# A change to a kernel

A Trainium2 kernel in raw Bass. Each change is traced through the code before it is run; then its result is given, and at the end why.

## The inputs

From the reference program:

~~~python
kernel_name = 'mk_adaln_d1_jaxref_r8_867e32'
_drawn_inputs = setup_inputs
def setup_inputs(seed: int=0):
    np.random.seed(seed)
    _w = jnp.asarray
    def _L0_attn_setup():
        import jax, jax.numpy as jnp
        import numpy as np
        import math
        D_MODEL = 128
        NUM_HEADS = 16
        D_K = D_MODEL // NUM_HEADS
        B, S = (2, 256)
        def _linear_weight(key, out_f, in_f):
            return jax.random.normal(key, (out_f, in_f), jnp.float32) * math.sqrt(2.0 / in_f)
        key = jax.random.key(seed)
        ks = jax.random.split(key, 5)
        x = jax.random.normal(ks[0], (B, S, D_MODEL), jnp.float32)
        return {'x': x, 'Wq': _linear_weight(ks[1], D_MODEL, D_MODEL), 'bq': jnp.zeros((D_MODEL,), jnp.float32), 'Wk': _linear_weight(ks[2], D_MODEL, D_MODEL), 'bk': jnp.zeros((D_MODEL,), jnp.float32), 'Wv': _linear_weight(ks[3], D_MODEL, D_MODEL), 'bv': jnp.zeros((D_MODEL,), jnp.float32), 'Wo': _linear_weight(ks[4], D_MODEL, D_MODEL), 'bo': jnp.zeros((D_MODEL,), jnp.float32)}
    _L0_attn_in = _L0_attn_setup()
    def _L0_ffn_setup():
        import jax, jax.numpy as jnp
        import numpy as np
        B, T, E = (2, 256, 128)
        NEXP, TOPK, INTER = (8, 2, 176)
        key = jax.random.key(seed)
        ks = jax.random.split(key, 5)
        s = 0.02
        return {'x': jax.random.normal(ks[0], (B, T, E), dtype=jnp.float32), 'gate_w': jax.random.normal(ks[1], (NEXP, E), dtype=jnp.float32) * s, 'wg': jax.random.normal(ks[2], (NEXP, INTER, E), dtype=jnp.float32) * s, 'wu': jax.random.normal(ks[3], (NEXP, INTER, E), dtype=jnp.float32) * s, 'wd': jax.random.normal(ks[4], (NEXP, E, INTER), dtype=jnp.float32) * s}
    _L0_ffn_in = _L0_ffn_setup()
    _L0_c = _w((lambda *s: np.random.randn(*s).astype(np.float32) * 0.05)(16, 128))
    _L0_wmod = _w((lambda *s: np.random.randn(*s).astype(np.float32) * 0.05)(128, 6 * 128) * 128 ** (-0.5))
    _d = {'L0_attn_x': _L0_attn_in['x'], 'L0_attn_Wq': _L0_attn_in['Wq'], 'L0_attn_bq': _L0_attn_in['bq'], 'L0_attn_Wk': _L0_attn_in['Wk'], 'L0_attn_bk': _L0_attn_in['bk'], 'L0_attn_Wv': _L0_attn_in['Wv'], 'L0_attn_bv': _L0_attn_in['bv'], 'L0_attn_Wo': _L0_attn_in['Wo'], 'L0_attn_bo': _L0_attn_in['bo'], 'L0_ffn_gate_w': _L0_ffn_in['gate_w'], 'L0_ffn_wg': _L0_ffn_in['wg'], 'L0_ffn_wu': _L0_ffn_in['wu'], 'L0_ffn_wd': _L0_ffn_in['wd'], 'L0_c': _L0_c, 'L0_wmod': _L0_wmod}
    _x0 = _d['L0_attn_x']
    _d['L0_attn_x'] = jax.random.normal(jax.random.fold_in(jax.random.key(seed), 1), (16, 512, 128), dtype=_x0.dtype)
    del _x0
    return _d
def setup_inputs(seed=0):
    import zlib
    import numpy as np
    out = dict(_drawn_inputs(seed))
    spreads = {'L0_attn_bq': (0.0, 0.687),
     'L0_attn_bk': (0.0, 0.8),
     'L0_attn_bv': (0.0, 0.1),
     'L0_attn_bo': (0.0, 0.327)}
    factors = {'L0_ffn_gate_w': 8.0, 'L0_ffn_wg': 8.0, 'L0_ffn_wu': 8.0, 'L0_ffn_wd': 8.0}
    for name, (base, spread) in spreads.items():
        noise = np.random.default_rng([zlib.crc32(name.encode()), seed]).standard_normal(out[name].shape)
        drawn = base * np.exp(spread * noise) if base else spread * noise
        out[name] = jnp.asarray(drawn.astype(out[name].dtype))
    for name, factor in factors.items():
        out[name] = (out[name] * factor).astype(out[name].dtype)
    return out
~~~

## The kernel

This version passes the check below. Parts that the changes do not touch are left out, as marked.

~~~python
import math
from contextlib import ExitStack
import concourse.bass as bass
import numpy as np
from concourse import mybir
F32 = mybir.dt.float32
BF16 = mybir.dt.bfloat16
I32 = mybir.dt.int32
U32 = mybir.dt.uint32
ALU = mybir.AluOpType
ACT = mybir.ActivationFunctionType
AX = mybir.AxisListType
P = 128
NB, S, D = 16, 512, 128
NH, DK = 16, 8
NE, INTER = 8, 176
QT = S // P
# ... lines 18 to 20 left out
HALF = INTER // 2
EPS = 1e-5
SCALE = 1.0 / math.sqrt(DK)
PAIRS = NH // 2
GROUP = 4
NG = NH // GROUP
NS = NB * NG
# ... lines 28 to 30 left out
VW = 32
# ... lines 32 to 34 left out
PV_BANK, MISC_BANK = 6, 7
XT_BANK, GU_BANK, HT_BANK, Y_BANK = 0, 1, 3, 4
AREAS = 3
STEPS = NH * QT // 2
FILLS = 2 * STEPS
AHEAD_STEPS = 16
SBB = 8
NSB = NB // SBB
FULL = SBB * QT
REGION = FULL + 1
REGIONS = NE + 1
TILES = 2 * SBB * QT + NE
X_ROWS = NSB * REGIONS * REGION * P
XW = D + 2
BLANKS = 2 * NSB * NE
Y_ROWS = 2 * NB * S + BLANKS * P
NTILE = NSB * TILES
PAIR = 2 * TILES // SBB
NPAIR = NTILE // PAIR
SLOTS = 18
AHEAD = 8
LAG = SBB // 2
PADDED = -(-PAIR // 4) * 4
ROW_C, ROW_S, ROW_KEEP, ROW_AT, ROW_BASE, ROW_G = (sum((D, D, 1, 1, NE)[:i]) for i in range(6))
ROW_N = ROW_G + D
# ... lines 60 to 68 stand in the diff
    if d is None:
        return f(n)
    assert f(n + 4) - f(n + 2) == f(n + 2) - f(n)
    return d * (f(n + 2) - f(n)) + f(n)
def wait(eng, sem, f, n, d):
    v = lin(f, n, d)
    if not isinstance(v, int) or v > 0:
        eng.wait_ge(sem, v)
def batch_of(n, d):
    return n if d is None else d * 2 + n
def area_of(i):
    return 1 if i == FILLS - 1 else i % AREAS
def area_taken(b, i):
    n, j = b, i
    while n >= -2:
        n, j = (n, j - 1) if j else (n - 1, FILLS - 1)
        if area_of(j) != area_of(i):
            continue
        step, exps = n * STEPS + j // 2, j % 2
        first = 0 if exps else -AHEAD_STEPS
        if first <= step < NB * STEPS - (0 if exps else AHEAD_STEPS):
            return exps, step - first + 1
    return None, 0
def along(eng, sem, f, q, d):
# ... lines 93 to 105 stand in the diff
        step = ("o", s - 2, NS)
    else:
        step = {3: ("v", b + 1, NB), 6: ("oT", b - 1, NB), 7: ("y", b - 1, NB), 10: ("x1", b - 1, NB),
                11: ("hT", b + 2, NB), 14: ("q", b + 2, NB), 15: ("k", b + 2, NB)}.get(k)
    return step[:2] if step and 0 <= step[1] < step[2] else None
# ... lines 111 to 117 stand in the diff
    with ExitStack() as ctx:
        def sb(name, shape, dt=F32):
            return ctx.enter_context(nc.sbuf_tensor(name, shape, dt))
        def sem(name):
            return ctx.enter_context(nc.semaphore(name))
        q_parts_d = nc.dram_tensor("q_parts_d", [NB, TERMS, P, S], BF16, kind="Internal").ap()
        k_parts_d = nc.dram_tensor("k_parts_d", [NB, TERMS, P, S], BF16, kind="Internal").ap()
        prm_d = nc.dram_tensor("prm_d", [NB, P, PRM], F32, kind="Internal").ap()
        row_d = nc.dram_tensor("row_d", [NB, ROW_N], F32, kind="Internal").ap()
        xs_d = nc.dram_tensor("xs_d", [X_ROWS, XW], F32, kind="Internal").ap()
        ys_d = nc.dram_tensor("ys_d", [Y_ROWS, D], F32, kind="Internal").ap()
        x1_d = nc.dram_tensor("x1_d", [NB, S, D], F32, kind="Internal").ap()
        ident = sb("ident", [P, P])
        identb = sb("identb", [P, P], BF16)
        tri = sb("tri", [P, P])
        ones = sb("ones", [P, P])
        blank = sb("blank", [P, XW - 1 + BLANKS])
        place = sb("place", [P, 2 * QT + BLANKS])
        maps = sb("maps", [1, MAP_N])
        rank = sb("rank", [P, QT, NE])
        w_t = sb("w_t", [P, 4, D])
        wqT, wkT, wvT, woT = (w_t[:, i, :] for i in range(4))
# ... lines 140 to 155 left out
        probs = sb("probs", [P, 2, GROUP, QT * S])
        x_all = probs[:, 0, :, :].rearrange("p a (t d) -> p (a t) d", d=D)
        ffn_nat = probs[:, 1, 0:3, 0:HID]
        ones_rows = probs[0:2, 1, 3, 0:S // 2].bitcast(BF16)
        wmod_s = probs[:, 1, 3, S // 2:S // 2 + 6 * D]
        mod_r = probs[0:NB, 1, 3, S // 2 + 6 * D:S // 2 + 9 * D].rearrange("p (a d) -> p a d", d=D)
        w_nat = probs[:, 1, 0, HID:HID + 4 * D].rearrange("p (a d) -> p a d", d=D)
        st6 = probs[:, 1, 1, HID:HID + 6 * NT].rearrange("p (t k) -> p t k", k=6)
        rs4 = probs[:, 1, 1, HID + 6 * NT:HID + 10 * NT].rearrange("p (a t) -> p a t", t=NT)
        gtmp_r = probs[0:NB, 1, 2, HID:HID + 3 * D].rearrange("p (a d) -> p a d", d=D)
        q_st = [sb(f"q_st{i}", [P, PAIRS, S], BF16) for i in range(2)]
        k_st = [sb(f"k_st{i}", [P, PAIRS, S], BF16) for i in range(2)]
        v_aug = [sb(f"v_aug{i}", [P, QT, NH, VW]) for i in range(2)]
# ... lines 169 to 179 left out
        shift = [sb(f"shift{i}", [P, 2, 2 * 2 * QT], BF16) for i in range(2)]
        shift_t = [sb(f"shift_t{i}", [4 * 2 * QT, P], BF16) for i in range(2)]
        o_aug = [sb(f"o_aug{i}", [P, S]) for i in range(2)]
        o_rs = sb("o_rs", [P, QT, GROUP])
        o_n = sb("o_n", [P, QT, NH, DK])
# ... lines 185 to 199 left out
        before = sb("before", [P, 2, NE])
# ... lines 201 to 211 left out
        part = parts(probs[:, :, :, :].rearrange("p a b s -> p (a b s)"))
# ... lines 213 to 231 left out
        count = part(NE)[0:1]
# ... lines 233 to 241 left out
        ps = ctx.enter_context(nc.psum_tensor("ps", [P, 8, S], F32))
        misc = ps[:, MISC_BANK, :]
# ... lines 244 to 261 left out
        misc_drained = sem("misc_drained")
# ... lines 263 to 272 left out
        exps_done = sem("exps_done")
        pv_ready = sem("pv_ready")
        pv_taken = sem("pv_taken")
# ... lines 276 to 312 left out
        at = misc_order()
# ... lines 314 to 321 left out
        MAP_AT = COUNT_AT[1] - 1
# ... lines 323 to 337 left out
        def _(sp):
# ... lines 339 to 375 left out
            def load_x_a(n, d):
                wait(sp, misc_drained, lambda n: at["hT", n - 1] + 1 if n > 1 else 0, n, d)
# ... lines 378 to 380 left out
            def load_x_r(n, d):
                wait(sp, misc_drained, lambda n: at["x1", n - 1] + 1 if n else 0, n, d)
# ... lines 383 to 385 left out
            def stack_shift(b, g, d):
                wait(sp, misc_drained, lambda b: at["shift", NG * b + g] + 1, b, d)
# ... lines 388 to 409 left out
            def store_x1(n, d):
                wait(sp, misc_drained, lambda n: at["x1", n] + 1, n, d)
# ... lines 412 to 517 left out
            STORE_X1_AT = divmod(LATE.index((NB, 10)) + 2, PAIR)
# ... lines 519 to 558 left out
        def _(pe):
            def setup_bank(i):
                if i >= 2:
                    pe.wait_ge(setup_drained, i - 1)
                return ps[:, i % 2, :]
            pe.wait_ge(consts_loaded, 16 * N_CONSTS)
            bank = setup_bank(SETUP_W)
            for i in range(4):
                mm = pe.transpose(bank[:, P * i:P * (i + 1)], w_nat[:, i, :], ident[:, :])
            mm.then_inc(setup_filled, 1)
# ... lines 569 to 576 left out
            for i in range(3):
                mm = pe.matmul(bank[:, NB * i:NB * (i + 1)], wmod_s[:, D * i:D * (i + 1)], c_t[:, :], start=True, stop=True)
            mm.then_inc(setup_filled, 1)
            def ffn_weights():
# ... lines 581 to 583 left out
                for i, (w, c0, n, width) in enumerate(FFN_GROUPS):
                    bank = setup_bank(SETUP_FFN + i)
                    for m in range(n):
                        mm = pe.transpose(bank[0:width, P * m:P * (m + 1)],
                                          ffn_nat[:, w, width * (c0 + m):width * (c0 + m + 1)], ident[:, :])
                    mm.then_inc(setup_filled, 1)
            pe.wait_ge(setup_drained, SETUP_MOD + 1)
            def misc_step(kind, n, g, d):
                key = (lambda n: (kind, NG * n + g)) if kind in ("shift", "o") else (lambda n: (kind, n))
                wait(pe, misc_drained, lambda n: at[key(n)], n, d)
                if kind == "hT":
                    wait(pe, xn_ready, lambda n: n + 1, n, d)
                    for t in range(QT):
                        mm = pe.transpose(misc[:, P * t:P * (t + 1)], x_n[:, t, :], ident[:, :])
                elif kind == "q":
                    mm = pe.matmul(misc, wqT, h_t[:, :], start=True, stop=True)
                elif kind == "k":
                    mm = pe.matmul(misc, wkT, h_t[:, :], start=True, stop=True)
                elif kind == "v":
                    for t in range(QT):
                        mm = pe.matmul(misc[:, P * t:P * (t + 1)], h_t[:, P * t:P * (t + 1)], wvT,
                                       start=True, stop=True)
                elif kind == "shift":
                    wait(pe, shift_ready, lambda n: NG * n + g + 1, n, d)
                    mm = pe.transpose(misc_bf[0:8 * QT, 0:P],
                                      shift[g % 2][:, :, :].rearrange("p i r -> p (i r)"), identb[:, :])
                elif kind == "o":
                    wait(pe, pv_taken, lambda n: NG * n + g + 1, n, d)
                    for t in range(QT):
                        mm = pe.transpose(misc[:, P * t:P * (t + 1)], o_aug[g % 2][:, P * t:P * (t + 1)], ident[:, :])
                elif kind == "oT":
                    for t in range(QT):
                        mm = pe.transpose(misc[:, P * t:P * (t + 1)],
                                          o_n[:, t, :, :].rearrange("p h e -> p (h e)"), ident[:, :])
                elif kind == "y":
                    mm = pe.matmul(misc, woT, o_t[:, :], start=True, stop=True)
                elif kind == "x1":
                    for t in range(QT):
                        mm = pe.transpose(misc[:, P * t:P * (t + 1)], z[:, P * t:P * (t + 1)], ident[:, :])
                elif kind == "h2T":
                    wait(pe, h2_ready, lambda n: n + 1, n, d)
                    for t in range(QT):
                        mm = pe.transpose(misc[:, P * t:P * (t + 1)], h2[n % 2][:, 0, t, 0:D], ident[:, :])
                elif kind == "score":
                    for t in range(QT):
                        mm = pe.matmul(misc[:, NE * t:NE * (t + 1)], h2_t[:, P * t:P * (t + 1)], gw_t[:, :],
                                       start=True, stop=True)
                elif kind == "count":
                    pe.wait_ge(map_step, 1)
                    mm = pe.matmul(misc[0:1, 0:NE], ones[:, 0:1], counts, start=True, stop=True)
                elif kind == "where":
                    wait(pe, route_step, lambda n: ROUTE_STEPS * n + 13, n, d)
                    either = route[:, 7, :, :]
                    pe.matmul(misc[:, 0:QT * NE], tri[:, :], either.rearrange("p t e -> p (t e)"), start=True, stop=False)
                    for t in range(QT - 1):
                        pe.matmul(misc[:, NE * (t + 1):QT * NE], ones[:, :],
                                  either[:, t:t + 1, :].to_broadcast([P, QT - 1 - t, NE]), start=False, stop=False)
# ... lines 641 to 648 stand in the diff
                        misc_step(kind, n // NG, n % NG, d)
                    else:
                        misc_step(kind, n, 0, d)
            def free_area(b, i, d):
                exps, _ = area_taken(b, i)
                if exps is not None:
                    wait(pe, exps_done if exps else maxes_done, lambda b: area_taken(b, i)[1], b, d)
            def slot(b, k, d=None):
                    g, hh = divmod(k, GROUP)
                    s = NG * b + g
                    exps, looks = 0 <= s < NS, 0 <= s + 2 < NS
                    j, js, bs = 2 * g + hh // 2, (2 * g + hh // 2 + GROUP) % PAIRS, b + (g + 2) // NG
                    for half in range(2):
                        t, step = 2 * (hh % 2) + half, 2 * k + half
                        if looks:
                            if k == 8 and half == 0:
                                wait(pe, stack_ready, lambda b: 16 * STACK_DMAS * (b + 2), b, d)
                            free_area(b, 2 * step, d)
                            for side in range(2):
                                rows = slice(SIDE * side, SIDE * side + SHIFT)
# ... lines 669 to 674 stand in the diff
                            free_area(b, 2 * step + 1, d)
                            for side in range(2):
                                rows = slice(SIDE * side, SIDE * side + SHIFT + 2)
# ... lines 678 to 698 stand in the diff
            def count_tokens(i):
                pe.wait_ge(map_step, MAP_STEPS * i + 1)
                pe.matmul(misc[0:1, 0:NE], ones[:, 0:1], counts, start=True, stop=True).then_inc(counts_summed, 1)
            misc_step("hT", 0, 0, None)
            misc_step("q", 0, 0, None)
            misc_step("k", 0, 0, None)
            ffn_weights()
            pe.wait_ge(setup_drained, N_SETUP)
            pe.wait_ge(fills_done, 6)
            pe.wait_ge(more_loaded, 16 * N_MORE)
            for b in range(-1, FIRST):
                batch(b)
            with pe.Fori(0, LOOP) as d:
                batch(FIRST, d)
                batch(FIRST + 1, d)
            for b in range(FIRST + 2 * LOOP, NB - 1):
                batch(b)
            batch(NB - 1)
            for k in range(GROUP):
                slot(NB, k)
            pe.wait_ge(map_step, MAP_STEPS)
            pe.wait_ge(exps_done, STEPS * NB)
            def turn_rows(m, q, d):
                along(pe, x_loaded[m % SLOTS], lambda q: 16 * ((PAIR * q + m) // SLOTS + 1), q, d)
                along(pe, xt_taken, lambda q: PAIR * q + m, q, d)
                pe.transpose(ps[:, XT_BANK, 0:P], x_in[m % SLOTS][:, 0:D], ident[:, :]).then_inc(xt_ready, 1)
            def up(m, q, d, e):
                along(pe, xt_taken, lambda q: PAIR * q + m + 1, q, d)
                along(pe, hid_ready, lambda q: PAIR * q + m - 1, q, d)
                for i, w in enumerate((wg_t, wu_t)):
                    mm = pe.matmul(ps[:, GU_BANK + m % 2, INTER * i:INTER * (i + 1)], x_t[m % 2],
                                   w[:, :, :].rearrange("p c h -> p (c h)")[:, bass.ds(e * INTER, INTER)],
                                   start=True, stop=True)
                mm.then_inc(gu_ready, 1)
            def turn_hidden(m, q, d):
                along(pe, hid_ready, lambda q: PAIR * q + m + 1, q, d)
                along(pe, hidt_taken, lambda q: PAIR * q + m, q, d)
                for i in range(2):
                    mm = pe.transpose(ps[0:HALF, HT_BANK, P * i:P * (i + 1)], hid[m % 2][:, HALF * i:HALF * (i + 1)],
                                      ident[:, :])
                mm.then_inc(hidt_ready, 1)
            def down(m, q, d, e):
                along(pe, hidt_taken, lambda q: PAIR * q + m + 1, q, d)
                along(pe, y_taken, lambda q: PAIR * q + m - 1, q, d)
                for i in range(2):
                    mm = pe.matmul(ps[:, Y_BANK + m % 2, 0:D], hid_t[m % 2][:, P * i:P * (i + 1)],
                                   wd_t[:, bass.ds(e * 2 + i, 1), :].rearrange("p a d -> p (a d)"),
                                   start=(i == 0), stop=(i == 1))
                mm.then_inc(y_ready, 1)
            def pair(q, d=None):
                experts = {}
                def read_experts(m, back=0):
                    place_q = slice(q - back, q - back + 1) if d is None else bass.ds(d + (q - back), 1)
                    experts.update(zip(range(m - back * PAIR, min(m + 4, PAIR) - back * PAIR), nc.values_load_multi_w_load_instructions(
                        tile_expert[:, place_q, m:m + 4].rearrange("p q m -> p (q m)"),
                        engines=[mybir.EngineType.PE], min_val=0, max_val=NE - 1,
                        skip_runtime_bounds_check_because="a count of at most NE experts, limited to NE - 1")[1]))
                if PAIR * q < NTILE:
                    read_experts(0)
                for m in range(PAIR):
# ... lines 759 to 772 left out
                    if i < len(LATE):
                        slot(*LATE[i])
                    elif i == len(LATE):
# ... lines 776 to 787 left out
        def _(act):
# ... lines 789 to 793 left out
            bank = ps[:, SETUP_W % 2, :]
# ... lines 795 to 799 left out
            bank = ps[:, SETUP_GC % 2, :]
# ... lines 801 to 805 left out
            act.copy(mod[:, :, :].rearrange("p a b -> p (a b)"), ps[:, SETUP_MOD % 2, 0:3 * NB]).then_inc(setup_drained, 1)
            def ffn_weights():
                act.wait_ge(setup_filled, SETUP_MOD2 + 1)
                act.copy(mod_r[:, :, :].rearrange("p a d -> p (a d)"), ps[0:NB, SETUP_MOD2 % 2, 0:3 * D]).then_inc(setup_drained, 1)
                for i, (w, c0, n, width) in enumerate(FFN_GROUPS):
                    act.wait_ge(setup_filled, SETUP_FFN + i + 1)
                    act.copy((wg_t, wu_t, wd_t)[w][:, c0:c0 + n, :].rearrange("p k d -> p (k d)"),
                             ps[0:width, (SETUP_FFN + i) % 2, 0:P * n]).then_inc(setup_drained, 1)
            def prm_of(n):
                return prm_a if n else prm[:, 0, :]
            def normalise(n, d, tiles):
# ... lines 817 to 819 left out
                elif tiles[0] == 0:
                    wait(act, xa_loaded, lambda n: 32 * n, n, d)
                    wait(act, misc_filled, lambda n: at["hT", n - 1] + 1 if n else 0, n, d)
# ... lines 823 to 826 left out
                    ins.then_inc(xn_ready, 1)
            def misc_drain(kind, n, d):
                wait(act, misc_filled, lambda n: at[kind, n] + 1, n, d)
                if kind == "hT":
                    ins = act.activation(h_t[:, :], misc, ACT.Identity, scale=prm_of(n)[:, CA:CA + 1], bias=prm_of(n)[:, SA:SA + 1])
                elif kind in ("q", "k"):
                    full, i = (q32, 0) if kind == "q" else (k32, 1)
                    wait(act, split_ready, lambda n: 2 * (n - 1) + i + 1, n, d)
                    ins = act.activation(full[:, :], misc, ACT.Identity, bias=bias[:, i:i + 1])
                elif kind == "v":
                    wait(act, pv_ready, lambda n: NG * (n - 1), n, d)
                    ins = act.copy(v_aug[n % 2][:, :, :, 0:DK], misc.rearrange("p (t h e) -> p t h e", t=QT, e=DK))
                elif kind == "oT":
                    ins = act.activation(o_t[:, :], misc, ACT.Identity, bias=bias[:, 2:3])
                elif kind == "h2T":
                    ins = act.copy(h2_t[:, :], misc)
                elif kind == "y":
                    wait(act, xr_loaded, lambda n: 32 * (n + 1), n, d)
                    ins = act.activation(z[:, :], misc, ACT.Identity, scale=prm_t[:, GA:GA + 1], bias=prm_t[:, GABO:GABO + 1])
                ins.then_inc(misc_drained, 1)
            def slot(b, k, d=None):
                    g, hh = divmod(k, GROUP)
# ... lines 849 to 854 stand in the diff
                            act.activation(probs[:, g % 2, pair_at:pair_at + 2, S * t:S * (t + 1)],
                                           ps[:, 2 * area:2 * area + 2, :], ACT.Exp, scale=SCALE).then_inc(exps_done, 1)
                        if hh == 0 and half == 0 and 0 <= s - 2 < NS:
                            wait(act, pv_ready, lambda b: NG * b + g - 1, b, d)
# ... lines 859 to 875 stand in the diff
            normalise(0, None, range(QT))
            misc_drain("hT", 0, None)
            misc_drain("q", 0, None)
            misc_drain("k", 0, None)
            ffn_weights()
            for b in range(-1, FIRST):
                batch(b)
            with act.Fori(0, LOOP) as d:
                batch(FIRST, d)
                batch(FIRST + 1, d)
            for b in range(FIRST + 2 * LOOP, NB):
                batch(b)
            for k in range(GROUP):
                slot(NB, k)
            def pair(q, d=None):
                for m in range(PAIR):
                    i = PAIR * q + m
                    if i + 1 < NTILE:
                        along(act, xt_ready, lambda q: PAIR * q + m + 2, q, d)
                        along(act, gu_ready, lambda q: PAIR * q + m, q, d)
                        act.copy(x_t[(m + 1) % 2], ps[:, XT_BANK, 0:P]).then_inc(xt_taken, 1)
                    if i < NTILE:
                        along(act, gu_ready, lambda q: PAIR * q + m + 1, q, d)
                        along(act, hid_ready, lambda q: PAIR * q + m - 1, q, d)
                        act.activation(silu[m % 2], ps[:, GU_BANK + m % 2, 0:INTER], ACT.Silu).then_inc(silu_done, 1)
                    if 0 <= i - 2 < NTILE:
                        along(act, y_ready, lambda q: PAIR * q + m - 1, q, d)
                        along(act, y_stored[(m - 2) % SLOTS], lambda q: 16 * ((PAIR * q + m - 2) // SLOTS), q, d)
                        act.activation(y_out[(m - 2) % SLOTS], ps[:, Y_BANK + m % 2, 0:D], ACT.Identity,
                                       scale=x_in[(m - 2) % SLOTS][:, D:D + 1]).then_inc(y_taken, 1)
                    if i < len(LATE):
                        slot(*LATE[i])
            act.wait_ge(xt_ready, 1)
            act.copy(x_t[0], ps[:, XT_BANK, 0:P]).then_inc(xt_taken, 1)
# ... lines 910 to 916 left out
        def _(dve):
            steps = [0]
            def settled(ins):
                steps[0] += 1
                ins.then_inc(dve_step, 1)
                dve.wait_ge(dve_step, steps[0])
# ... lines 923 to 966 left out
            def misc_drain(kind, n, g, d):
                key = (lambda n: (kind, NG * n + g)) if kind in ("shift", "o") else (lambda n: (kind, n))
                if kind == "shift":
                    wait(dve, misc_filled, lambda n: at[key(n)] + 1, n, d)
                    wait(dve, shift_stacked, lambda n: 32 * (NG * n + g - 1), n, d)
                    dve.tensor_copy(shift_t[g % 2][:, :], misc_bf[0:8 * QT, 0:P]).then_inc(misc_drained, 1)
                elif kind == "o":
                    wait(dve, misc_filled, lambda n: at[key(n)] + 1, n, d)
                    v = misc.rearrange("p (t i e) -> p t i e", t=QT, i=GROUP)
                    dve.reciprocal(o_rs[:, :, :], v[:, :, :, DK]).then_inc(o_rs_ready, 1)
                    wait(dve, o_rs_ready, lambda n: NG * n + g + 1, n, d)
                    dve.tensor_tensor(o_n[:, :, GROUP * g:GROUP * (g + 1), :], v[:, :, :, 0:DK],
                                      o_rs[:, :, :].unsqueeze(3).to_broadcast([P, QT, GROUP, DK]), ALU.mult
                                      ).then_inc(misc_drained, 1)
                elif kind == "x1":
                    wait(dve, misc_filled, lambda n: at[key(n)] + 1, n, d)
                    wait(dve, xr_loaded, lambda n: 32 * (n + 1), n, d)
                    wait(dve, x1_stored, lambda n: 16 * n, n, d)
                    wait(dve, h2_ready, lambda n: n, n, d)
                    dve.tensor_tensor(x1_s[:, :, :].rearrange("p t d -> p (t d)"), misc,
                                      x_r[:, :, :].rearrange("p t d -> p (t d)"), ALU.add).then_inc(misc_drained, 1)
            def wide(v):
                return v.unsqueeze(2).to_broadcast([P, QT, NE])
            def router_step(i, n, d):
# ... lines 991 to 999 left out
                if i == 0:
                    wait(dve, misc_filled, lambda n: at["score", n] + 1, n, d)
                    wait(dve, route_step, lambda n: ROUTE_STEPS * n, n, d)
                    dve.tensor_copy(scores.rearrange("p t e -> p (t e)"), misc[:, 0:QT * NE]).then_inc(misc_drained, 1)
                elif i == 14:
                    wait(dve, misc_filled, lambda n: at["where", n] + 1, n, d)
                    wait(dve, row_loaded[n % 2], lambda n: 16 * (n // 2 + 1), n, d)
                    dve.tensor_tensor(place_all, misc[:, 0:QT * NE].rearrange("p (t e) -> p t e", e=NE),
                                      row[n % 2][:, ROW_BASE:ROW_G].unsqueeze(1).to_broadcast([P, QT, NE]), ALU.add
                                      ).then_inc(misc_drained, 1)
                else:
                    if i in (1, 7):
                        if i == 1:
                            wait(dve, misc_drained, lambda n: at["score", n] + 1, n, d)
# ... lines 1014 to 1028 left out
                    elif i == 15:
                        wait(dve, misc_drained, lambda n: at["where", n] + 1, n, d)
# ... lines 1031 to 1057 left out
                        ins = dve.tensor_copy(chosen_all[:, batch_of(n, d) if d is None else bass.ds(batch_of(n, d), 1), :],
                                              chosen_n[:, :])
                    ins.then_inc(route_step, 1)
            def norm_step(i, n, d):
                v, y, nmr, t = (ln2[:, j, :] for j in range(4))
                if i == 0:
                    wait(dve, stats_ready, lambda n: n + 1, n, d)
                    wait(dve, h2_ready, lambda n: n, n, d)
                    ins = dve.tensor_scalar(v, mv_b[:, :, 1], EPS, None, ALU.add)
                else:
                    wait(dve, ln_step, lambda n: LN_STEPS * n + i, n, d)
                    if i == 1:
                        ins = dve.tensor_scalar(y.bitcast(I32), v.bitcast(I32), -0.5, ROOT_SEED, ALU.mult, ALU.add)
                    elif i == LN_STEPS - 1:
                        ins = dve.scalar_tensor_tensor(nmr, mv_b[:, :, 0], -1.0, y, ALU.mult, ALU.mult)
                    elif i % 3 == 2:
                        ins = dve.scalar_tensor_tensor(t, y, -0.5, y, ALU.mult, ALU.mult)
                    elif i % 3 == 0:
                        ins = dve.tensor_tensor(t, t, v, ALU.mult)
                    else:
                        ins = dve.scalar_tensor_tensor(y, t, 1.5, y, ALU.add, ALU.mult)
                ins.then_inc(ln_step, 1)
# ... lines 1080 to 1087 stand in the diff
                    if 0 <= n < NB:
                        if place in NORM_AT:
                            norm_step(NORM_AT.index(place), n, d)
                        if place in ROUTER_AT:
                            router_step(ROUTER_AT.index(place), n, d)
            def slot(b, k, d=None):
                    g, hh = divmod(k, GROUP)
                    s = NG * b + g
                    looks = 0 <= s + 2 < NS
                    for t in range(QT):
                        spot = QT * k + t
                        if 0 <= b - 1 < NB:
                            if k == 11 and t == 0:
                                wait(dve, misc_drained, lambda b: at["x1", b - 1] + 1, b, d)
                                wait(dve, stats_ready, lambda b: b - 1, b, d)
                            if spot == AGGR_AT:
                                wait(dve, x1_stats, lambda b: 4 * b, b, d)
                                wait(dve, ln_step, lambda b: LN_STEPS * (b - 1), b, d)
                        if looks and t % 2 == 0:
                            step, tile = 2 * k + t // 2, 2 * (hh % 2) + t // 2
                            area = area_of(2 * step)
# ... lines 1109 to 1114 stand in the diff
                            if spot == AGGR_AT:
                                for i in range(QT):
                                    ins = dve.bn_aggr(mv_b[:, i, :], st_b[:, i, :])
                                ins.then_inc(stats_ready, 1)
                        later_steps(b, spot, d)
                    if looks and hh == GROUP - 1:
                        wait(dve, maxes_done, lambda b: 2 * GROUP * (NG * b + g + 3), b, d)
                        if s >= 0:
                            wait(dve, misc_filled, lambda b: at["shift", NG * b + g] + 1, b, d)
                        m = maxes[g % 2][:, :, :, :].rearrange("p a c q -> p (a c q)")
                        high, low = (shift[g % 2][:, i, :] for i in range(2))
# ... lines 1126 to 1136 stand in the diff
            def make_map(s, i):
                if i == 0:
                    dve.wait_ge(route_step, ROUTE_STEPS * SBB * (s + 1))
                    ins = dve.tensor_reduce(counts, chosen_all[:, SBB * s:SBB * (s + 1), :].rearrange("p b e -> p e b"), AX.X, ALU.add)
                else:
                    dve.wait_ge(map_step, MAP_STEPS * s + i)
                if i == 1:
                    if s == 0:
                        dve.wait_ge(misc_filled, at["count", 0] + 1)
                        dve.tensor_copy(count, misc[0:1, 0:NE]).then_inc(misc_drained, 1)
                        dve.wait_ge(misc_drained, at["count", 0] + 1)
                    else:
                        dve.wait_ge(counts_summed, s)
                        dve.tensor_copy(count, misc[0:1, 0:NE]).then_inc(counts_taken, 1)
                        dve.wait_ge(counts_taken, s)
                    ins = dve.tensor_tensor(fill_row[:, NE * s:NE * (s + 1)], count,
                                            maps[:, MAP_FILL + NE * s:MAP_FILL + NE * (s + 1)], ALU.add)
                elif i == 2:
                    ins = dve.tensor_tensor(needs, count.unsqueeze(2).to_broadcast([1, NE, FULL]),
                                            maps[:, MAP_THR:MAP_FILL].unsqueeze(1).to_broadcast([1, NE, FULL]), ALU.is_gt)
                elif i == 3:
                    ins = dve.tensor_reduce(need, needs, AX.X, ALU.add)
# ... lines 1159 to 1168 left out
                elif i == 8:
                    ins = dve.tensor_tensor(done, done, need.unsqueeze(1).to_broadcast([1, TILES, NE]), ALU.mult)
                elif i == 9:
                    ins = dve.tensor_reduce(start, done, AX.X, ALU.add)
                elif i == 10:
                    ins = dve.tensor_tensor(start, maps[:, MAP_TILE:MAP_TRI], start, ALU.subtract)
                elif i == 11:
                    ins = dve.scalar_tensor_tensor(start, owner, float(REGION), start, ALU.mult, ALU.add)
                elif i in (12, 13):
                    table, v, ops = ((tile_row, start, (float(s * REGIONS * REGION), float(P), ALU.add, ALU.mult)),
                                     (tile_expert, owner, (float(NE - 1), None, ALU.min)))[i - 12]
                    ins = dve.tensor_scalar(table[:, LAG * s:LAG * (s + 1), 0:PAIR], v.rearrange("p (q m) -> p q m", m=PAIR), *ops)
                ins.then_inc(map_step, 1)
            for b in range(-1, FIRST):
                batch(b)
            with dve.Fori(0, LOOP) as d:
                batch(FIRST, d)
                batch(FIRST + 1, d)
            for b in range(FIRST + 2 * LOOP, NB - 1):
                batch(b)
            for k in range(NH):
                slot(NB - 1, k)
                if k == MAP_AT:
                    for table in (tile_row, tile_expert):
                        settled(dve.memset(table[:, :, :], 0))
                    make_map(0, 0)
                for i in range(1 + 4 * (k - MAP_AT - 1), 1 + 4 * (k - MAP_AT)):
                    if 0 < i < MAP_STEPS:
                        make_map(0, i)
            for k in range(GROUP):
                slot(NB, k)
            def sum_part(j, i, q, d):
                op, half = divmod(i, 2)
                own = slice(half * S // 2, (half + 1) * S // 2)
                y = y_sum[j][:, own]
                if i == 0:
                    along(dve, sums_loaded[j], lambda q: 64 * (q - LAG + 1), q, d)
                if op:
                    along(dve, sum_step[j], lambda q: 6 * (q - LAG) + i - 1, q, d)
                if op == 0:
                    ins = dve.tensor_tensor(y, y, y_sum[j][:, S + half * S // 2:S + (half + 1) * S // 2], ALU.add)
                elif op == 1:
                    ins = gated(dve, y, gate_l[j])
                else:
                    ins = dve.tensor_tensor(y, y, x1_l[j][:, own], ALU.add)
                ins.then_inc(sum_step[j], 1)
            SUM_AT = [PAIR - 8, PAIR - 7]
            def pair(q, d=None):
                for m in range(PAIR):
                    i = PAIR * q + m
                    if 0 <= i - 1 < NTILE:
                        along(dve, hidt_ready, lambda q: PAIR * q + m, q, d)
                        along(dve, y_ready, lambda q: PAIR * q + m - 2, q, d)
                        dve.tensor_copy(hid_t[(m - 1) % 2], ps[0:HALF, HT_BANK, 0:2 * P]).then_inc(hidt_taken, 1)
                    if i < NTILE:
                        along(dve, silu_done, lambda q: PAIR * q + m + 1, q, d)
                        along(dve, hidt_ready, lambda q: PAIR * q + m - 1, q, d)
                        dve.tensor_tensor(hid[m % 2], silu[m % 2], ps[:, GU_BANK + m % 2, INTER:2 * INTER], ALU.mult
                                          ).then_inc(hid_ready, 1)
                    late = i - len(LATE)
                    if late < 0:
                        slot(*LATE[i])
# ... lines 1231 to 1251 left out
        def _(pool):
# ... lines 1253 to 1256 left out
            for i in range(2):
                pool.memset(v_aug[i][:, :, :, DK + 1:VW], 0.0).then_inc(fills_done, 1)
                pool.memset(v_aug[i][:, :, :, DK:DK + 1], 1.0).then_inc(fills_done, 1)
# ... lines 1260 to 1264 left out
            def split(kind, n, d):
                i = 0 if kind == "q" else 1
                full, parts, high, mid, low = (q32, q_parts, 0, 1, 2) if kind == "q" else (k32, k_parts, 2, 1, 0)
                wait(pool, misc_drained, lambda n: at[kind, n] + 1, n, d)
# ... lines 1269 to 1314 left out
            def pair(q, d=None):
                for m in range(PAIR):
# ... lines 1317 to 1319 left out
                    for n, first, burst in ((NB - 2, NORM_AT + 2, 1), (NB - 1, len(LATE), 2)):
# ... lines 1321 to 1330 left out
            NORM_AT = LATE.index((NB + 1, 0)) - 2
# ... lines 1332 to 1367 left out
~~~

## The check

Each version is built for the chip and then run in the instruction-level simulator with its race detector on. The run must end, and the outputs must be finite and agree with the reference within bounds. A version can fail by a data race, a semaphore race, a deadlock, NaN or inf, wrong values, a read of memory that it has not written, or a refusal by the build. The simulator fills memory that was never written with NaN and refuses most reads of bytes that still belong to an earlier tile.

## Change 1, to the kernel above

~~~diff
--- before.py
+++ after.py
@@ -60,9 +60,9 @@
 MAP_TILE, MAP_TRI, MAP_THR, MAP_FILL, MAP_N = (sum((TILES, NE * NE, FULL, NSB * NE)[:i]) for i in range(5))
 MAP_STEPS = 14
 ROOT_SEED = float(0x5F3759DF)
-LATE = [(NB, k) for k in range(GROUP, NH)] + [(NB + 1, k) for k in range(NH)] + [(NB + 2, k) for k in range(2)]
+LATE = [(NB, k) for k in range(GROUP, NH)] + [(NB + 1, k) for k in range(NH)]
 LATE_PAIRS = 2
-COUNT_AT = (NB - 1, 12)
+COUNT_AT = (NB - 1, 13)
 MAP_BURST = 3
 LN_STEPS, ROUTE_STEPS = 12, 25
 def lin(f, n, d):
@@ -93,13 +93,12 @@
     v = f(q) if d is None else d * (f(q + 1) - f(q)) + f(q)
     if not isinstance(v, int) or v > 0:
         eng.wait_ge(sem, v)
-def misc_at(b, k, end):
+def misc_at(b, k, half):
     g, r = divmod(k, GROUP)
     s = NG * b + g
-    if not end and (b, k) == COUNT_AT:
-        step = ("count", 0, 1)
-    elif not end:
-        step = {4: ("h2T", b - 2, NB), 6: ("score", b - 2, NB), 13: ("where", b - 2, NB)}.get(k)
+    if not half:
+        step = ("count", 0, 1) if (b, k) == COUNT_AT else {
+            4: ("h2T", b - 2, NB), 8: ("score", b - 2, NB), 12: ("where", b - 2, NB)}.get(k)
     elif r == 0:
         step = ("shift", s + 1, NS)
     elif r == 1:
@@ -111,7 +110,7 @@
 def misc_order():
     steps = [("hT", 0), ("q", 0), ("k", 0)]
     for b in range(-1, NB + 3):
-        steps += [misc_at(b, k, end) for k in range(NH) for end in (0, 1) if misc_at(b, k, end)]
+        steps += [misc_at(b, k, half) for k in range(NH) for half in (0, 1) if misc_at(b, k, half)]
     return {step: i for i, step in enumerate(steps)}
 def adaln_block(nc, x, Wq, bq, Wk, bk, Wv, bv, Wo, bo, gate_w, wg, wu, wd, c, wmod,
                 ident_c, tri_c, rank_c, slots_c, map_c, place_c, out):
@@ -641,8 +640,8 @@
                     mm = pe.matmul(misc[:, 0:QT * NE], ones[:, :], before[:, 0:1, :].to_broadcast([P, QT, NE]),
                                    start=False, stop=True)
                 mm.then_inc(misc_filled, 1)
-            def misc_steps(b, k, end, d):
-                step = misc_at(b, k, end)
+            def misc_steps(b, k, half, d):
+                step = misc_at(b, k, half)
                 if step:
                     kind, n = step
                     if kind in ("shift", "o"):
@@ -669,6 +668,9 @@
                                 mm = pe.matmul(ps[:, 2 * area_of(2 * step) + side, :], q_st[bs % 2][rows, js, P * t:P * (t + 1)],
                                                k_st[bs % 2][rows, js, :], start=True, stop=True)
                             mm.then_inc(scores_ready, 1)
+                        if half == (hh == 0):
+                            weigh_values(b, g, hh, d)
+                        misc_steps(b, k, half, d)
                         if exps:
                             if hh == 0 and half == 0:
                                 wait(pe, shift_stacked, lambda b: 32 * (NG * b + g + 1), b, d)
@@ -678,21 +680,20 @@
                                 mm = pe.matmul(ps[:, 2 * area_of(2 * step + 1) + side, :], k_st[b % 2][rows, j, P * t:P * (t + 1)],
                                                q_st[b % 2][rows, j, :], start=True, stop=True)
                             mm.then_inc(st_ready, 1)
-                        if half == 1:
-                            misc_steps(b, k, 0, d)
-                    if 0 <= s - 1 < NS:
-                        gp, bp = (g - 1) % NG, b + (g - 1) // NG
-                        if hh == 0:
-                            wait(pe, exps_done, lambda b: 2 * GROUP * (NG * b + g), b, d)
-                            wait(pe, pv_taken, lambda b: NG * b + g - 1, b, d)
-                            if gp == 0:
-                                wait(pe, misc_drained, lambda b: at["v", b] + 1, b, d)
-                        for i in range(GROUP):
-                            mm = pe.matmul(ps[VW * i:VW * (i + 1), PV_BANK, :], v_aug[bp % 2][:, hh, GROUP * gp + i, :],
-                                           probs[:, gp % 2, i, S * hh:S * (hh + 1)], start=(hh == 0), stop=(hh == QT - 1))
-                        if hh == QT - 1:
-                            mm.then_inc(pv_ready, 1)
-                    misc_steps(b, k, 1, d)
+            def weigh_values(b, g, hh, d):
+                s = NG * b + g
+                if 0 <= s - 1 < NS:
+                    gp, bp = (g - 1) % NG, b + (g - 1) // NG
+                    if hh == 0:
+                        wait(pe, exps_done, lambda b: 2 * GROUP * (NG * b + g), b, d)
+                        wait(pe, pv_taken, lambda b: NG * b + g - 1, b, d)
+                        if gp == 0:
+                            wait(pe, misc_drained, lambda b: at["v", b] + 1, b, d)
+                    for i in range(GROUP):
+                        mm = pe.matmul(ps[VW * i:VW * (i + 1), PV_BANK, :], v_aug[bp % 2][:, hh, GROUP * gp + i, :],
+                                       probs[:, gp % 2, i, S * hh:S * (hh + 1)], start=(hh == 0), stop=(hh == QT - 1))
+                    if hh == QT - 1:
+                        mm.then_inc(pv_ready, 1)
             def batch(b, d=None):
                 for k in range(NH):
                     slot(b, k, d)
@@ -849,6 +850,9 @@
                     s = NG * b + g
                     for half in range(2):
                         t, step = 2 * (hh % 2) + half, 2 * k + half
+                        other = misc_at(b, k, half)
+                        if other and other[0] in ("hT", "q", "k", "v", "oT", "y", "h2T"):
+                            misc_drain(*other, d)
                         if 0 <= s < NS:
                             area, pair_at = area_of(2 * step + 1), 2 * (hh // 2)
                             wait(act, st_ready, lambda b: STEPS * b + step + 1, b, d)
@@ -859,17 +863,11 @@
                             if s - 4 >= 0:
                                 wait(act, misc_filled, lambda b: at["o", NG * b + g - 4] + 1, b, d)
                             act.copy(o_aug[g % 2][:, :], ps[:, PV_BANK, :]).then_inc(pv_taken, 1)
-                        step = misc_at(b, k, 0)
-                        if half == 1 and step and step[0] == "h2T":
-                            misc_drain(*step, d)
                     if k == 12 and 0 <= b - 2 < NB:
                         wait(act, route_step, lambda b: ROUTE_STEPS * (b - 2) + 13, b, d)
                         act.activation(odds[:, 0, :], top[:, 3, :], ACT.Exp).then_inc(odds_ready, 1)
                     if 7 <= k < 7 + QT and b + 2 < NB:
                         normalise(b + 2, d, [k - 7])
-                    step = misc_at(b, k, 1)
-                    if step and step[0] in ("hT", "q", "k", "v", "oT", "y"):
-                        misc_drain(*step, d)
             def batch(b, d=None):
                 for k in range(NH):
                     slot(b, k, d)
@@ -1080,8 +1078,8 @@
             BATCH_TILES = NH * QT
             AGGR_AT = 48
             NORM_AT = [50 + i for i in range(LN_STEPS)]
-            ROUTER_AT = ([BATCH_TILES + 27 + i for i in range(14)]
-                         + [BATCH_TILES + 53 + i for i in range(13)])
+            ROUTER_AT = ([BATCH_TILES + 33 + i for i in range(14)]
+                         + [BATCH_TILES + 49 + i for i in range(13)])
             def later_steps(b, spot, d):
                 for lag in (1, 2, 3):
                     n, place = b - lag, BATCH_TILES * (lag - 1) + spot
@@ -1109,6 +1107,11 @@
                             wait(dve, scores_ready, lambda b: STEPS * b + step + AHEAD_STEPS + 1, b, d)
                             dve.tensor_reduce(maxes[g % 2][:, :, hh // 2, tile:tile + 1], ps[:, 2 * area:2 * area + 2, :],
                                               AX.X, ALU.max).then_inc(maxes_done, 1)
+                        other = misc_at(b, k, t // 2) if t % 2 == 0 else None
+                        if other and other[0] in ("shift", "o"):
+                            misc_drain(other[0], other[1] // NG, other[1] % NG, d)
+                        elif other and other[0] == "x1":
+                            misc_drain(other[0], other[1], 0, d)
                         if 0 <= b - 1 < NB:
                             if k == 11:
                                 dve.bn_stats(st_b[:, t, :], x1_s[:, t, :]).then_inc(x1_stats, 1)
@@ -1126,11 +1129,6 @@
                         dve.tensor_scalar(high, m, -1.0, None, ALU.mult).then_inc(shift_high, 1)
                         wait(dve, shift_high, lambda b: NG * b + g + 3, b, d)
                         dve.scalar_tensor_tensor(low, m, -1.0, high, ALU.mult, ALU.subtract).then_inc(shift_ready, 1)
-                    step = misc_at(b, k, 1)
-                    if step and step[0] in ("shift", "o"):
-                        misc_drain(step[0], step[1] // NG, step[1] % NG, d)
-                    elif step and step[0] == "x1":
-                        misc_drain(step[0], step[1], 0, d)
             def batch(b, d=None):
                 for k in range(NH):
                     slot(b, k, d)
~~~

### Trace

1. The diff, hunk by hunk.
   - `LATE` loses its two (NB + 2, k) slots. `COUNT_AT` moves from (15, 12) to (15, 13).
   - `misc_at` takes `half` instead of `end`. Score moves from k 6 to 8 and where from 13 to 12.
   - `misc_order` iterates over halves.
   - PE: the parameter `end` of `misc_steps` is renamed; PV matmuls (bank 6) become `weigh_values`. It and the misc step (bank 7) now stand between the score fill and the st fill of a half.
   - ACT: misc drains move to the top of the half they belong to.
   - DVE: `ROUTER_AT` becomes 64+33.. and 64+49... Drains of shift, o and x1 move inside the t loop, at t = 0 or 2.

2. `LATE`. PAIR = 2*72//8 = 18, and `LATE` now holds 12 + 16 = 28 slots, under 36. The last router step is the 27th, at place 64+49+12 = 125, which is lag 2, spot 61. For n = 15 that is b = 17, k = 15, the last `LATE` slot. Previously 64+53+12 = 129 fell in lag 3, spot 1, which needed (18, 0). So the two removed slots have no router step left. Their misc steps: h2T, score and where at b = 18 would give n = 16, which `0 <= step[1] < step[2]` rejects. The left-out code behind the uses of `len(LATE)` on PE, DVE and Pool cannot be judged.

3. `weigh_values` is defined after `slot` but in the same engine function, before `batch` calls it, so the name resolves. `half == (hh == 0)` is true once per k: half 1 for hh = 0, half 0 otherwise. All four hh run in order, with `start=(hh == 0)` and `stop=(hh == QT - 1)` intact, and the waits on `exps_done`, `pv_taken` and `v` travel along. At hh = 0 the wait is `exps_done` >= 8*(4b+g). Those exps belong to earlier groups, filled by PE before this point. ACT's `pv_taken` copy at hh = 0 waits for `pv_ready` of the group weighed earlier. Order on PE is kept.

4. Does a score step stall the misc chain? At k = 8, half 0, PE issues score; DVE drains it in `router_step(0)` at place 64+33, that is k = 8, t = 1. Shift follows on PE in half 1, and DVE drains shift at t = 2, spot 34. The drain order 33 then 34 matches the fill order. That closes it.

5. Does where stall? PE issues it at k = 12, half 0, after waiting for `route_step` 25n + 13. Steps 1 to 13 sit at spots 34 to 46, k = 11, t = 2, at the latest. Step 14 drains where at spot 49, and shift of k = 12 half 1 is drained at spot 50. ACT's `odds` waits for the same 13 at the end of k = 12. It needs PE's st fill of half 1, which needs where drained (spot 49) and the max of half 0 (spot 48). Nothing there points back to a later DVE spot.

6. h2T at k = 4, half 0, is drained by ACT at the top of that half, before its exp. Shift at half 1 is drained by DVE and waits on PE for h2T's drain; ACT's h2T drain needs only `misc_filled`. ACT's own drains of v, oT, y, hT, q and k are half 1 steps. Each stands before the half 1 exp, and PE issues the misc step before the st fill, so the order agrees.

7. Count, at (15, 13), half 0. Is anything else at k = 13? `divmod(13, 4)` is g = 3, r = 1, so s = 63. For half 1, `elif r == 1:` leads to `step = ("o", s - 2, NS)`, that is ("o", 61), and 0 <= 61 < 64. So PE issues count in half 0 and o 61 in half 1, with at[o 61] = at[count] + 1.

8. Who drains count? In `misc_order` every later step carries `wait(pe, misc_drained, lambda n: at[key(n)], n, d)`. So o 61 needs `misc_drained` >= at[count] + 1. The only increment for count is in `make_map(0, 1)`: `dve.tensor_copy(count, misc[0:1, 0:NE]).then_inc(misc_drained, 1)`.

9. Where does `make_map(0, 1)` stand on DVE? `MAP_AT = COUNT_AT[1] - 1` = 12. The loop runs `slot(NB - 1, k)` first. After k = 12 it does the memsets and `make_map(0, 0)`, and the range is 1+4*(-1) to 1, that is -3..0, which `0 < i` rejects. After k = 13 the range is 1..4, so `make_map(0, 1)` comes after the whole of slot(15, 13).

10. What is inside DVE's slot(15, 13)? At t = 0, `misc_at(15, 13, 0)` is count, which neither branch handles. At t = 2, `misc_at(15, 13, 1)` is ("o", 61), so `misc_drain("o", 15, 1, None)` runs. It begins with `wait(dve, misc_filled, ... at[key(n)] + 1 ...)`, where NG*15 + 1 = 61. That needs PE's o 61 transposes.

11. The cycle: DVE at t = 2 of slot(15, 13) waits for `misc_filled` of o 61. PE's o 61 waits for `misc_drained` at[count] + 1. That increment is issued by DVE only after slot(15, 13) ends. PE reaches o 61 with the counter one short, since count is the only step filled but not drained. Could the old code meet this? There count sat at (15, 12), end 0, and the end 1 step at k = 12 was ("shift", 64), rejected by NS = 64. `make_map(0, 1)` then ran after slot(15, 12), before o 61. The new position lost that empty place.

12. Does PE get as far as count? Its wait is `map_step` >= 1, incremented by `make_map(0, 0)` after slot(15, 12), which has no drain of a step after count. `route_step` 200 is batches 0 to 7, long past. So count fills, and the stall is at o 61 on every schedule.

13. Weighing: the routing moves, the shortened `LATE` and the PV move hold on the printed lines. The count step placed in front of o 61 makes DVE and PE wait on each other, whatever the timing. Batches before 15 show no printed conflict. The forecast is a deadlock in batch 15, slot 13.

Verdict before the run: it deadlocks (chance of passing: 3 in 100).

### Result

The version deadlocked.

~~~text
DeadlockException: Deadlock detected!
simulate(): machine quiescent with 16 timeline(s) still parked — deadlock:
  core 0 I-10039: parked on SemWait { wait: SyncWait { sync_type: semaphore, id: 131, ant_name: Some("st_ready"), wait_mode: sem_ge_imm, wait_value: Some(508), wait_reg: None }, receive_overhead_ns: 8 }
  core 0 I-12864: parked on SemWait { wait: SyncWait { sync_type: semaphore, id: 119, ant_name: Some("misc_filled"), wait_mode: sem_ge_imm, wait_value: Some(278), wait_reg: None }, receive_overhead_ns: 7 }
[cut]
~~~

## Trying a fix

Step 11 holds: `misc_filled` 278 is at[("o", 61)] + 1, DVE's wait, and `st_ready` 508 is ACT's, for slot (15, 13), half 1. Count needs a free half 0 with no DVE drain before `make_map(0, 1)`; (15, 11) also leaves slots for map step 13, otherwise never issued.

~~~diff
--- before.py
+++ after.py
@@ -63,5 +63,5 @@
 LATE = [(NB, k) for k in range(GROUP, NH)] + [(NB + 1, k) for k in range(NH)]
 LATE_PAIRS = 2
-COUNT_AT = (NB - 1, 13)
+COUNT_AT = (NB - 1, 11)
 MAP_BURST = 3
 LN_STEPS, ROUTE_STEPS = 12, 25
~~~

At (15, 11) half 1 is empty, hT 17 being rejected. DVE drains count after that slot, before it drains where at spot 49. `MAP_AT` becomes 10, so slots 11 to 14 issue map steps 1 to 13 and `map_step` reaches 14; at 13 it would have stopped at 13. The remaining risk is that map scratch, now written one slot earlier than in the original, overlaps something still live, or that a left-out line depends on the place. Chance of passing: 87 in 100.

The patched version passed the check.

The pass confirms that the cycle is gone and that the map is complete under the simulator; the patched version was not run on a chip. The patch cures the fault. It gives up the later place for count, which now stands one slot earlier than before the change; the other hunks stay. Map scratch lies in left-out lines, so its lifetime is borne out by the run alone.

## Why change 1 failed

The rule comes from the code: misc steps share one bank and one count, so a step's drain has to be issued on its engine before that engine waits for the fill of any later step, or for PE work that stands behind such a fill. Before the change the end 1 step beside count was rejected by NS, and `make_map(0, 1)` came before the next DVE drain. The semaphore cycle would hang a chip as well; not run.

The trace in hindsight. Step 2 names the wrong misc steps for the two removed slots: h2T, score and where sit at k 4, 8 and 12, while (18, 0) and (18, 1) would give shift 73 and o 70, which NS rejects. Steps 7 to 11 decided it, and they hold.

The trace missed a second fault. In step 9's loop, `MAP_AT` = 12 leaves k = 13, 14 and 15, giving steps 1–4, 5–8 and 9–12. So `make_map(0, 13)`, the `tile_expert` step, is not issued in that loop, although `MAP_STEPS` is 14. The patched version lacks this fault: 1–4, 5–8, 9–12, then 13 in slots 11 to 14. No run shows it, since the cycle comes first.

The passing run settles the doubts of steps 2 to 6 about `LATE`, the PV move and the router spots, as far as the simulator sees. Step 2 left the left-out code behind the uses of `len(LATE)` open.

To carry over. When a fill moves to another slot, check whether the engine that drains it waits for a later fill first. Here the drain of o 61 would come before `make_map(0, 1)` even at the end of slot (15, 13), so the place of count decides, not the move of the drains inside the slot. When a start index moves, recount whether a fixed burst per slot still issues every step.
